# A change to a kernel

A Trainium2 kernel in raw Bass. Each change is traced through the code before it is run; then its result is given, and at the end why.

## The inputs

The reference program's inputs, by name, type and shape:

~~~text
L0_attn_a_x: float32 [8, 512, 128]
L0_attn_a_W_in: float32 [128, 256]
L0_attn_a_b_in: float32 [256]
L0_attn_a_W_gate: float32 [128, 256]
L0_attn_a_b_gate: float32 [256]
L0_attn_a_conv_w: float32 [256, 1, 4]
L0_attn_a_conv_b: float32 [256]
L0_attn_a_A_log: float32 [256, 16]
L0_attn_a_D_skip: float32 [256]
L0_attn_a_W_delta: float32 [256, 256]
L0_attn_a_b_delta: float32 [256]
L0_attn_a_W_B: float32 [256, 16]
L0_attn_a_W_C: float32 [256, 16]
L0_attn_a_W_out: float32 [256, 128]
L0_attn_a_b_out: float32 [128]
L0_attn_b_w_qkv: float32 [128, 384]
L0_attn_b_b_qkv: float32 [384]
L0_attn_b_w_out: float32 [128, 128]
L0_attn_b_b_out: float32 [128]
L0_ffn_wg: float32 [8, 128]
L0_ffn_bg: float32 [8]
L0_ffn_Wgate: float32 [8, 512, 128]
L0_ffn_Wup: float32 [8, 512, 128]
L0_ffn_Wdown: float32 [8, 128, 512]
~~~

## The kernel

This version passes the check below. Parts that the changes do not touch are left out, as marked.

~~~python
import concourse.bass as bass
from concourse import mybir
from contextlib import ExitStack
def hybrid_layer_kernel(nc, x, w_in, b_in, w_gate, b_gate, conv_w, conv_b, a_log, d_skip, w_delta,
                        b_delta, w_b, w_c, ssm_w_out, ssm_b_out, w_qkv, b_qkv, att_w_out, att_b_out,
                        router_w, router_b, ffn_gate, ffn_up, ffn_down, att_consts, moe_consts, out, stages=None):
    fp32 = mybir.dt.float32
    bf16 = mybir.dt.bfloat16
    ALU = mybir.AluOpType
    ACT = mybir.ActivationFunctionType
    AX = mybir.AxisListType
    if stages is None:
        stages = ("ssm", "moe", "att", "moe")
    B, L, D = x.shape
    P = 128
    T = B * L // P
    TB = L // P
# ... lines 18 to 24 left out
    HC = HID // P
    EPS = 1e-5
    TH = T // 2
    NB = (2 * P * TH + E * (P - 1)) // P
# ... lines 29 to 34 stand in the diff
    DECAYS = 4
    NH = 16
    DH = D // NH
    G = 4
    R = NH // G
    STRIDE, WINDOW = 32, 64
    KS_N = L // STRIDE
    BAND = P + 2 * WINDOW
    reach = [(WINDOW if t == 0 else 0, BAND - (WINDOW if t == TB - 1 else 0)) for t in range(TB)]
    TERMS_Q = (0, 0, 0, 1, 1, 2)
    TERMS_K = (0, 1, 2, 0, 1, 0)
    TR = len(TERMS_Q) * DH
    ctx = ExitStack()
    with ctx:
# ... lines 49 to 52 left out
        ts, ds = bass.ts, bass.ds
        bank = [ctx.enter_context(nc.psum_tensor(f"bank{i}", [P, 512], fp32)) for i in range(2)]
        score = [ctx.enter_context(nc.psum_tensor(f"score{i}", [P, 4, BAND], fp32)) for i in range(2)]
        bank += [score[i // 2][:, 2 * (i % 2):2 * (i % 2) + 2, :].rearrange("p a b -> p (a b)") for i in range(4)]
        bank += [ctx.enter_context(nc.psum_tensor(f"bank{i}", [P, 512], fp32)) for i in range(6, 8)]
        X = sb("X", [P, T, D])
        xnT = sb("xnT", [P, T * P])
        ident = sb("ident", [P, P])
        ones_row = sb("ones_row", [1, P])
        stats = sb("stats", [P, T, 6])
        mv = sb("mv", [P, T, 2])
        std = sb("std", [P, T])
        rstd = sb("rstd", [P, T])
        eps_col = sb("eps_col", [P, 1])
        zeros = sb("zeros", [P, D])
        xn = sb("xn", [P, 2, TB, D])
# ... lines 69 to 73 left out
        wd_sb = sb("wd_sb", [P, E, HC, D])
        scr = ExitStack()
        def tmp(name, shape, dt=fp32):
            return scr.enter_context(nc.sbuf_tensor(name, shape, dt))
# ... lines 78 to 81 left out
        w_out_sb = tmp("w_out_sb", [P, J, D])
        b_out_row = tmp("b_out_row", [1, D])
# ... lines 84 to 119 left out
        xna = tmp("xna", [P, T, D])
        logits = tmp("logits", [P, TH, E])
        lrank = tmp("lrank", [P, TH, E])
        rest = tmp("rest", [P, TH, E])
        one1 = tmp("one1", [P, TH, E])
# ... lines 125 to 131 stand in the diff
        n_blocks = tmp("n_blocks", [P, E])
        ends = tmp("ends", [P, E])
        starts = tmp("starts", [P, E])
# ... lines 135 to 141 stand in the diff
        expert = tmp("expert", [1, 2, WORDS], mybir.dt.int32)
        mc = tmp("mc", [P, 2 * P + E * TH + TH + NB + E + E])
        xg = tmp("xg", [P, 2, D])
        xgT = tmp("xgT", [P, 2, P])
        sg = tmp("sg", [P, 2, HID])
# ... lines 147 to 153 stand in the diff
            at += n
        before, ones_sq, keep, thresholds, counting, fall, ones_e = mc_parts
        scr.close()
        scr = ExitStack()
        xt = tmp("xt", [P, 2, L])
        wqkv_sb = tmp("wqkv_sb", [P, 3 * D])
        wo_sb = tmp("wo_sb", [P, G, D])
        bo_row = tmp("bo_row", [1, D])
        bqk_sb = tmp("bqk_sb", [P, 2])
        bv_all = tmp("bv_all", [P, NH, DH])
        bv_str = tmp("bv_str", [P, G, DH])
        consts_f = tmp("consts_f", [P, 2 * BAND + L + P])
        consts_b = tmp("consts_b", [P, 2 * BAND + L], bf16)
# ... lines 167 to 170 left out
        ks = tmp("ks", [P, 2, NH // 2, L], bf16)
        va = tmp("va", [P, 2, TB, NH, 32])
        vs_ = tmp("vs_", [P, 2, G, 32])
# ... lines 174 to 179 left out
        pt = tmp("pt", [P, 2, TB * BAND])
# ... lines 181 to 185 left out
        band_q = consts_b[:, 0:BAND]
        band_k = consts_b[:, BAND:2 * BAND]
        far_k = consts_b[:, 2 * BAND:]
        den_pick = consts_f[:, 2 * BAND + L:]
        sorted_x = [nc.dram_tensor(f"sorted_x{c}", (NB * P, D), fp32).ap() for c in range(2)]
        sorted_y = [nc.dram_tensor(f"sorted_y{c}", (NB * P, D), fp32).ap() for c in range(2)]
# ... lines 192 to 199 left out
        s_xt = sem("s_xt")
        s_xnT = sem("s_xnT")
# ... lines 202 to 249 left out
        s_ys = [sem(f"s_ys{p}") for p in range(2)]
        s_yg = [sem(f"s_yg{g}") for g in range(TB)]
        s_a1 = sem("s_a1")
        s_ad = sem("s_ad")
        s_out = sem("s_out")
        a_w = sem("a_w")
        a_cst = sem("a_cst")
        a_wo = sem("a_wo")
        a_xt = sem("a_xt")
# ... lines 259 to 264 left out
        a_v = sem("a_v")
        a_va = sem("a_va")
# ... lines 267 to 289 left out
        def _(sp):
            xv = x.rearrange("b (t p) d -> p (b t) d", p=P)
            for c in range(4):
                sp.dma_start(X[:, ts(c, T // 4), :], xv[:, ts(c, T // 4), :]).then_inc(s_x[c], 16)
            nc_allow = ctx.enter_context(nc.allow_non_contiguous_dma(reason="small per-channel vectors"))
            if "ssm" in stages:
# ... lines 296 to 307 left out
                for r in range(3):
                    loads.append((w_bc_sb[:, :, r, 0:NS], w_b.rearrange("(j p) n -> p j n", p=P)))
                    loads.append((w_bc_sb[:, :, r, NS:2 * NS], w_c.rearrange("(j p) n -> p j n", p=P)))
                assert len(loads) == 18
                for dst, src in loads:
                    sp.dma_start(dst, src).then_inc(s_w, 16)
            if "moe" in stages:
# ... lines 315 to 318 left out
                ]:
                    sp.dma_start(dst, src).then_inc(s_wf, 16)
                sp.wait_ge(s_cst, 3)
                for c in range(2):
                    sp.dma_start(sorted_x[c].rearrange("(n p) d -> p n d", p=P),
                                 zeros[:, None, :].to_broadcast([P, NB, D])).then_inc(s_z, 16)
            def moe_blocks(m, c):
                q = 2 * m + c
                sp.wait_ge(s_sc[c], 16 * 2 * TH * (m + 1))
                def load(j, p):
                    if not (isinstance(j, int) and j < 2):
                        sp.wait_ge(s_tx, q * NB + j - 1)
                    sp.dma_start(xg[:, p, :], sorted_x[c][ts(j, P), :]).then_inc(s_xl[p], 16)
                def store(j, p):
                    sp.wait_ge(s_yb, q * NB + j + 1)
                    sp.dma_start(sorted_y[c][ts(j, P), :], y_sb[:, p, :]).then_inc(s_ys[p], 16)
# ... lines 335 to 337 left out
                with sp.Fori(0, (NB - 3) // 2) as i:
# ... lines 339 to 343 left out
            def moe(k):
                m = stages[:k].count("moe")
                if k and stages[k - 1] == "ssm":
                    sp.wait_ge(s_res, B)
                elif k:
                    sp.wait_ge(a_res, B)
                sp.dma_start(mc[:, :], moe_consts).then_inc(s_mc, 16)
                if m == 0:
                    sp.dma_start(wd_sb[:, :, :, :], ffn_down).then_inc(s_wd, 16)
# ... lines 353 to 360 stand in the diff
                         (bqk_sb[:, :], b_qkv[0:2 * D].rearrange("(c p) -> p c", p=P)),
                         (bv_all[:, :, :], bv.rearrange("(a h d) -> a h d", a=1, h=NH).to_broadcast([P, NH, DH])),
                         (consts_f[:, :], att_consts)]
                for r in range(R):
                    loads.append((bv_str[ts(r, 32), :, :],
                                  bv.rearrange("(g r d) -> r g d", g=G, r=R)[r:r + 1].to_broadcast([32, G, DH])))
                for dst, src in loads:
                    sp.dma_start(dst, src).then_inc(a_w, 16)
                sp.wait_ge(a_cst, 1)
                for r in range(R):
                    sp.dma_start(wo_sb[32 * r:32 * r + DH, :, :],
                                 att_w_out.rearrange("(g r d) n -> r d g n", g=G, r=R)[r]).then_inc(a_wo, 16)
                def stack(b, p):
                    sp.wait_ge(a_sp, 2 * b + 2)
                    if not (isinstance(b, int) and b < 2):
                        sp.wait_ge(a_pv, NH * (b - 1))
                    sp.dma_start(qk_dram[p].rearrange("c t p n -> p c t n"), qk_p[:, :, :, :]).then_inc(a_st, 16)
                    sp.wait_ge(a_st, 16 * b + 16)
                    for c, (dst, terms) in enumerate(((qs, TERMS_Q), (ks, TERMS_K))):
                        for z in range(2):
                            for i, t in enumerate(terms):
                                src = qk_dram[p, c, t].rearrange("(m z d) n -> z d m n", z=2, d=DH)[z]
                                at = 64 * z + DH * i
                                sp.dma_start(dst[at:at + DH, p, :, :], src).then_inc(a_ld[p], 16)
                def stack_max(b, p):
                    sp.wait_ge(a_mp, 2 * b + 2)
                    for z in range(2):
                        for t in range(3):
                            at = 64 * z + TR + t
                            sp.dma_start(qs[at:at + 1, p, :, :], m_p[ts(z, NH // 2), t, :]).then_inc(a_ml[p], 16)
# ... lines 391 to 393 left out
                with sp.Fori(0, (B - 2) // 2) as i:
# ... lines 395 to 397 left out
            for k, stage in enumerate(stages):
                if stage == "moe":
                    moe(k)
                elif stage == "att":
                    attention(k)
            last = stages[-1]
            if last == "moe":
                sp.wait_ge(s_ad, T * stages.count("moe"))
            elif last == "ssm":
                sp.wait_ge(s_res, B)
            else:
                sp.wait_ge(a_res, B)
            ov = out.rearrange("b (t p) d -> p (b t) d", p=P)
            for c in range(4):
                sp.dma_start(ov[:, ts(c, T // 4), :], X[:, ts(c, T // 4), :]).then_inc(s_out, 16)
            sp.wait_ge(s_out, 64)
        @block.gpsimd
        def _(pool):
# ... lines 416 to 432 left out
            def ssm_split_bc(b, p, k):
# ... lines 434 to 436 left out
                elif k == 1:
# ... lines 438 to 446 left out
            def ssm_batch(b, p, last):
                for n in range(NS):
# ... lines 449 to 456 left out
                    if not last and n == 10:
                        ssm_split_bc(b + 1, 1 - p, 0)
                        ssm_split_bc(b + 1, 1 - p, 1)
                    if not last and n == 11:
                        ssm_split_bc(b + 1, 1 - p, 2)
                    if not last and n == 14:
                        ssm_u(b + 1, 1 - p)
            if "ssm" in stages:
# ... lines 465 to 468 left out
                with pool.Fori(0, (B - 2) // 2) as i:
# ... lines 470 to 472 left out
            def moe(m):
                for c in range(2):
# ... lines 475 to 477 left out
                    for t in range(TH):
                        for k in range(2):
                            nc.gpsimd.indirect_dma_start(
                                sorted_x[c], bass.IndirectOffsetOnAxis(ap=row[:, c, k, t:t + 1], axis=0),
                                xna[:, TH * c + t, :], None).then_inc(s_sc[c], 16)
                for c in range(2):
                    q = 2 * m + c
                    for p in range(2):
                        pool.wait_ge(s_ys[p], 16 * OF_PARITY[p] * (q + 1))
# ... lines 487 to 516 stand in the diff
                    pool.wait_ge(a_sa, 2 * b + 2)
                    pool.wait_ge(a_sp, 2 * b + 1)
                    nc.gpsimd.tensor_tensor(qk_p[:, :, 2, :], qk_r[:, :, :], qk_p[:, :, 1, :], ALU.subtract).then_inc(a_sp, 1)
                def att_split_max(b, p):
                    pool.wait_ge(a_ma, 3 * b + 2)
                    nc.gpsimd.tensor_tensor(m_r[:, :], m_f[:, :], m_p[:, 0, :], ALU.subtract).then_inc(a_mp, 1)
# ... lines 523 to 541 stand in the diff
        def _(act):
            def layer_norm(k):
                for c in range(2):
                    act.wait_ge(s_var, 2 * k + c + 1)
                    if k == 0 and c == 0:
                        act.wait_ge(s_cst, 2 if stages[0] == "ssm" else 7)
                    nc.scalar.activation(std[:, ts(c, TH)], mv[:, ts(c, TH), 1], ACT.Sqrt, bias=eps_col[:, :]).then_inc(s_std, 1)
                    for b in range(c * B // 2, (c + 1) * B // 2):
                        act.wait_ge(s_xt, B * k + b + 1)
                        nc.scalar.activation(xnT[:, ts(b, L)], bank[b % 2][:, :], ACT.Copy).then_inc(s_xnT, 1)
                    if stages[k] == "moe":
# ... lines 553 to 558 stand in the diff
                if k in (0, 1):
                    nc.scalar.activation(xz[:, p, k, PAD:], ps[:, :], ACT.Identity,
                                         bias=b_in_sb[:, k:k + 1]).then_inc(s_unita, 1)
                elif k in (2, 3):
# ... lines 563 to 566 left out
                elif k in (4, 5):
                    nc.scalar.activation(lin[:, J + k - 4, :], ps[:, :], ACT.Identity,
                                         bias=conv_b_sb[:, k - 4:k - 3]).then_inc(s_unita, 1)
                elif k == 6:
                    if not (isinstance(b, int) and b == 0):
                        act.wait_ge(s_bcs, 3 * b)
                    nc.scalar.activation(bc_f[:, :], ps[0:96, :], ACT.Copy).then_inc(s_unita, 1)
                    act.wait_ge(s_unita, 9 * b + 7)
                    nc.scalar.activation(bc3[:, p, :], bc_f[:, :], ACT.Copy).then_inc(s_bc, 1)
# ... lines 576 to 586 left out
            def ssm_soft(b, k):
# ... lines 588 to 590 left out
                elif k == 1:
# ... lines 592 to 603 left out
            def ssm_row_b(b, n):
# ... lines 605 to 607 left out
                nc.scalar.activation(b_sb[:, n % ROWS_B, :], bank_b[n % 2][:, :], ACT.Copy).then_inc(s_bcp, 1)
            def ssm_batch(b, p, first, last):
                if first:
                    ssm_row_b(b, 0)
                for n in range(NS):
                    if n + 1 < NS:
                        ssm_row_b(b, n + 1)
                    elif not last:
# ... lines 616 to 623 left out
                    if not last:
                        ssm_prepare(b + 1, 1 - p, n)
            def moe_blocks(m, c):
                base = (2 * m + c) * NB
                def tokens(j, p):
# ... lines 629 to 631 left out
                    nc.scalar.activation(xgT[:, p, :], bank[5][:, 0:P], ACT.Copy).then_inc(s_xgT, 1)
# ... lines 633 to 637 left out
                def turned(j, p):
# ... lines 639 to 641 left out
                    nc.scalar.activation(hidT[:, p, :, :], bank[4][:, :].rearrange("p (c n) -> p c n", c=HC),
                                         ACT.Copy).then_inc(s_ht, 1)
# ... lines 644 to 652 left out
                with act.Fori(1, NB // 2) as i:
# ... lines 654 to 657 left out
            def att_split(b, p):
                act.wait_ge(a_qf, b + 1)
                if not (isinstance(b, int) and b == 0):
                    act.wait_ge(a_st, 16 * b)
# ... lines 662 to 667 stand in the diff
                    act.wait_ge(a_ml[1 - p], 96 * (k + p))
                nc.scalar.activation(m_f[:, :], bank[0][0:NH, :], ACT.Copy).then_inc(a_ma, 1)
                act.wait_ge(a_ma, 3 * b + 1)
                nc.scalar.activation(m_p[:, 0, :], m_f[:, :], ACT.Copy).then_inc(a_ma, 1)
                act.wait_ge(a_mp, 2 * b + 1)
                nc.scalar.activation(m_p[:, 1, :], m_r[:, :], ACT.Copy).then_inc(a_ma, 1)
            def att_exps(b, p):
                def sums(g):
                    act.wait_ge(a_pv, NH * b + R * (g + 1))
                    if not (isinstance(b, int) and b == 0 and g < 2):
                        act.wait_ge(a_on, G * b + g - 1)
                    nc.scalar.activation(ots[:, g % 2, :], bank[6 + g % 2][:, :], ACT.Copy).then_inc(a_ot, 1)
                for h_ in range(NH):
                    g = h_ // R
                    if h_ % R == 0:
                        act.wait_ge(a_tf, G * b + g + 1)
                        if not (isinstance(b, int) and b == 0 and g < 2):
                            act.wait_ge(a_pv, NH * b + R * (g - 1))
                        nc.scalar.activation(pts[:, g % 2, :], bank[1][:, :], ACT.Exp).then_inc(a_ef, 1)
                    act.wait_ge(a_t, NH * b + h_ + 1)
                    if not (isinstance(b, int) and b == 0 and h_ < 2):
                        act.wait_ge(a_pv, NH * b + h_ - 1)
                    nc.scalar.activation(pt[:, h_ % 2, WINDOW:TB * BAND - WINDOW],
                                         score[h_ % 2][:, :, :].rearrange("p a b -> p (a b)")[:, WINDOW:TB * BAND - WINDOW],
                                         ACT.Exp).then_inc(a_e, 1)
                    if h_ >= R + 1 and (h_ - R - 1) % R == 0:
                        sums((h_ - R - 1) // R)
                sums(G - 1)
            for k, stage in enumerate(stages):
                layer_norm(k)
                if stage == "ssm":
# ... lines 699 to 706 left out
                    with act.Fori(0, (B - 2) // 2) as i:
                        ssm_batch(2 * i + 1, 1, False, False)
                        ssm_batch(2 * i + 2, 0, False, False)
                    ssm_batch(B - 1, 1, False, True)
                elif stage == "moe":
# ... lines 712 to 728 stand in the diff
            def layer_norm(k):
                if k == 0:
                    pe.wait_ge(s_cst, 3)
                moe = stages[k] == "moe"
                for b in range(B):
                    p = b % 2
                    pe.wait_ge(s_xn, B * k + b + 1)
                    if B * k + b >= 2:
                        pe.wait_ge(s_xnT, B * k + b - 1)
                    for t in range(TB):
                        src = xna[:, TB * b + t, :] if moe else xn[:, p, t, :]
                        mm = nc.tensor.transpose(bank[p][:, ts(t, P)], src, ident[:, :])
# ... lines 741 to 746 stand in the diff
                pe.wait_ge(s_wf, 16 * 4)
                if c:
                    pe.wait_ge(s_row, 2 * m + c)
                for t in range(TH):
                    mm = nc.tensor.matmul(bank[7][:, ts(t, E)], xnT[:, ts(TH * c + t, P)], rw_sb[:, :], start=True,
# ... lines 752 to 758 left out
            def ssm_unit(b, p, k, part=None):
# ... lines 760 to 762 left out
                elif k == 1:
                    if not (isinstance(b, int) and b == 0):
                        pe.wait_ge(s_unita, 9 * b)
                elif k == 7:
                    if not (isinstance(b, int) and b < 2):
                        pe.wait_ge(s_res, b - 1)
                elif not part:
                    pe.wait_ge(s_unita, 9 * b + (k - 1 if k < 6 else k if k == 6 else 7))
                ps = bank_pre[(k + (k > 5)) % 2]
                xs = xnT[:, ts(b, L)]
                if k < 4:
                    w = w_in_sb if k < 2 else w_gate_sb
                    mm = nc.tensor.matmul(ps[:, :], w[:, ts(k % 2, P)], xs, start=True, stop=True)
                elif k < 6:
# ... lines 777 to 781 left out
                else:
                    pe.wait_ge(s_silu, b + 1)
                    for c in range(J):
                        w = w_bc_sb[:, c, :, :] if k == 6 else w_delta_sb[:, c, ts(k - 7, P)]
# ... lines 786 to 810 left out
            def ssm_out(b, p, last):
                pe.wait_ge(s_gt, b + 1)
                if not last:
# ... lines 814 to 816 left out
                for t in range(TB):
                    nc.tensor.matmul(bank_pre[0][:, ts(t, P)], ones_row[:, :], b_out_row[:, :], start=True, stop=False,
                                     skip_group_check=True)
                    for j in range(J):
                        mm = nc.tensor.matmul(bank_pre[0][:, ts(t, P)], gated[:, j, ts(t, P)], w_out_sb[:, j, :],
                                              start=False, stop=(j == J - 1), skip_group_check=True)
                mm.then_inc(s_op, 1)
            def ssm_batch(b, p, first, last):
# ... lines 825 to 828 left out
                for n in range(NS):
                    if n + 1 < NS:
                        ssm_row_c(b, p, n + 1)
                    elif not last:
# ... lines 833 to 835 left out
                    elif not last:
# ... lines 837 to 839 left out
                    elif not first:
                        ssm_accumulate(b - 1, NS - 1, 1)
                    if not last:
# ... lines 843 to 845 left out
                if last:
                    ssm_accumulate(b, NS - 1, 1)
                    ssm_out(b, p, True)
            def moe_blocks(m, c):
                base = (2 * m + c) * NB
                def experts(i):
                    word = pe.value_load(expert[0:1, c, ds(i, 1)], min_val=0, max_val=E ** DIGITS - 1)
                    return [(word // E ** r) % E for r in range(DIGITS)]
                def tokens(j, p):
                    pe.wait_ge(s_xl[p], 16 * ((2 * m + c) * OF_PARITY[p] + 1) + (j - p) * 8)
# ... lines 856 to 858 left out
                def gate_up(w, out, done, e, p):
                    nc.tensor.matmul(out[:, None, :], xgT[:, p, :], w[:, ds(e, 1), :], start=True, stop=True).then_inc(done, 1)
                def hidden(j, p):
# ... lines 862 to 864 left out
                    for ch in range(HC):
                        mm = nc.tensor.transpose(bank[4][:, ts(ch, P)], hid[:, p, ts(ch, P)], ident[:, :])
# ... lines 867 to 904 left out
            def att_project(b, p):
                pe.wait_ge(a_xt, b + 1)
                if isinstance(b, int) and b == 1:
                    pe.wait_ge(a_qf, 1)
                elif not (isinstance(b, int) and b == 0):
                    pe.wait_ge(a_ot, G * (b - 1))
                for c in range(2):
                    mm = nc.tensor.matmul(bank[6 + c][:, :], wqkv_sb[:, ts(c, D)], xt[:, p, :], start=True, stop=True)
                mm.then_inc(a_qk, 1)
                if not (isinstance(b, int) and b == 0):
                    pe.wait_ge(a_mx, NH * b)
                for t in range(TB):
                    nc.tensor.matmul(bank[2][:, ts(t, P)], xt[:, p, ts(t, P)], wqkv_sb[:, 2 * D:], start=True, stop=True,
                                     skip_group_check=True)
                wv = wqkv_sb[:, 2 * D:].rearrange("p (g r d) -> p r g d", g=G, r=R)
                for r in range(R):
                    mm = nc.tensor.matmul(bank[4][32 * r:32 * r + KS_N, 0:G * DH], xt[:, p, 0:L:STRIDE], wv[:, r, :, :],
                                          start=True, stop=True)
                mm.then_inc(a_v, 1)
            def att_scores(b, p, k):
# ... lines 925 to 938 left out
                for qt in range(TB):
                    lo, hi = reach[qt]
                    for g in range(G):
# ... lines 942 to 947 left out
                        for c in range(2):
                            nc.tensor.matmul(sc[:, 2 * c:2 * c + 2, :], identb[:, :],
                                             band_q[:, None, :].to_broadcast([P, 2, BAND]), start=True, stop=False,
                                             skip_group_check=True)
                        for r in range(R):
                            z, m = r // 2, 2 * g + r % 2
                            k0 = P * qt - WINDOW
                            mm = nc.tensor.matmul(sc[:, r, lo:hi], qs[64 * z:64 * z + TR, p, m, ts(qt, P)],
                                                  ks[64 * z:64 * z + TR, p, m, k0 + lo:k0 + hi], start=False, stop=True,
                                                  skip_group_check=True)
                        mm.then_inc(a_s, 1)
            def att_max(b, p):
                pe.wait_ge(a_mn, b + 1)
                for qt in range(TB):
                    mm = nc.tensor.transpose(bank[0][0:NH, ts(qt, P)], mxn[:, qt, :, :].rearrange("p z m -> p (z m)"), ident[:, :])
                mm.then_inc(a_mt, 1)
            def att_heads(b, p, k, last):
                TM = TR + 3
                def far(g):
                    if g == 0:
                        pe.wait_ge(a_va, b + 1 if last else b + 2)
# ... lines 969 to 971 left out
                    for r in range(R):
                        h_ = R * g + r
                        at = 64 * (h_ % 2)
                        mm = nc.tensor.matmul(bank[1][32 * r:32 * r + KS_N, :], ks[at:at + TM, p, h_ // 2, 0:L:STRIDE],
                                              qs[at:at + TM, p, h_ // 2, :], start=False, stop=True, skip_group_check=True)
                    mm.then_inc(a_tf, 1)
                def near(h_):
# ... lines 979 to 983 left out
                    for c in range(2):
                        nc.tensor.matmul(sc[:, 2 * c:2 * c + 2, :], identb[:, :],
                                         band_k[:, None, :].to_broadcast([P, 2, BAND]), start=True, stop=False,
                                         skip_group_check=True)
                    at = 64 * (h_ % 2)
                    for kt in range(TB):
                        lo, hi = reach[kt]
                        q0 = P * kt - WINDOW
                        mm = nc.tensor.matmul(sc[:, kt, lo:hi], ks[at:at + TM, p, h_ // 2, ts(kt, P)],
# ... lines 993 to 995 left out
                def sums(h_):
                    g, r = h_ // R, h_ % R
# ... lines 998 to 1003 left out
                    for kt in range(TB):
                        lo, hi = reach[kt]
                        q0 = P * kt - WINDOW
                        nc.tensor.matmul(acc[ts(r, 32), q0 + lo:q0 + hi], va[:, p, kt, h_, :],
                                         pt[:, h_ % 2, BAND * kt + lo:BAND * kt + hi], start=(kt == 0), stop=False,
                                         skip_group_check=True)
                    nc.tensor.matmul(acc[ts(r, 32), :], vs_[ts(r, 32), p, g, :], pts[ts(r, 32), g % 2, :],
                                     start=False, stop=True, skip_group_check=True).then_inc(a_pv, 1)
                pe.wait_ge(a_ml[p], 96 * (k + 1))
                for h_ in range(NH):
                    if h_ % R == 0:
                        far(h_ // R)
# ... lines 1016 to 1018 left out
                    if h_ >= R + 2 and (h_ - R - 2) % R == 0:
                        att_spread(b, (h_ - R - 2) // R, last)
                sums(NH - 1)
            def att_spread(b, g, last):
# ... lines 1023 to 1025 left out
                elif g == 0:
                    pe.wait_ge(a_res, b)
                elif g == G - 1 and not last:
# ... lines 1029 to 1032 left out
            def att_out(b):
                pe.wait_ge(a_on, G * (b + 1))
                for t in range(TB):
                    nc.tensor.matmul(bank[0][:, ts(t, P)], ones_row[:, :], bo_row[:, :], start=True, stop=False,
                                     skip_group_check=True)
                    for g in range(G):
                        mm = nc.tensor.matmul(bank[0][:, ts(t, P)], otn[:, g, ts(t, P)], wo_sb[:, g, :], start=False,
                                              stop=(g == G - 1), skip_group_check=True)
                mm.then_inc(a_op, 1)
            def att_step(b, p, k, project=True):
                att_heads(b, p, k, False)
                att_scores(b + 1, 1 - p, k + p)
                att_max(b + 1, 1 - p)
                att_spread(b, G - 1, False)
                if project:
                    att_project(b + 2, p)
                att_out(b)
            for k, stage in enumerate(stages):
                layer_norm(k)
                if stage == "ssm":
                    pe.wait_ge(s_xnT, B * (k + 1))
# ... lines 1054 to 1059 left out
                    with pe.Fori(0, (B - 2) // 2) as i:
                        ssm_batch(2 * i + 1, 1, False, False)
                        ssm_batch(2 * i + 2, 0, False, False)
                    ssm_batch(B - 1, 1, False, True)
                elif stage == "moe":
# ... lines 1065 to 1075 stand in the diff
                    att_step(0, 0, 0)
                    with pe.Fori(0, (B - 4) // 2) as i:
                        att_step(2 * i + 1, 1, i)
                        att_step(2 * i + 2, 0, i + 1)
                    att_step(B - 3, 1, B // 2 - 2)
                    att_step(B - 2, 0, B // 2 - 1, False)
# ... lines 1082 to 1085 left out
        def _(dve):
            vec = nc.vector
            def layer_norm(k, c):
                moe = stages[k] == "moe"
                if k and stages[k - 1] == "ssm":
                    dve.wait_ge(s_res, B)
                elif k and stages[k - 1] == "moe":
                    dve.wait_ge(s_ad, T * stages[:k].count("moe") - (TH if c == 0 else 0))
                elif k:
                    dve.wait_ge(a_res, B)
                for t in range(TH * c, TH * (c + 1)):
                    if k == 0 and t % (T // 4) == 0:
                        dve.wait_ge(s_x[4 * t // T], 16)
                    vec.bn_stats(stats[:, t, :], X[:, t, :]).then_inc(s_lnst, 1)
                dve.wait_ge(s_lnst, T * k + TH * (c + 1))
                for t in range(TH * c, TH * (c + 1)):
                    vs = vec.bn_aggr(mv[:, t, :], stats[:, t, :])
                vs.then_inc(s_var, 1)
                dve.wait_ge(s_std, 2 * k + c + 1)
                vec.reciprocal(rstd[:, ts(c, TH)], std[:, ts(c, TH)]).then_inc(s_rstd, 1)
                dve.wait_ge(s_rstd, 2 * k + c + 1)
                for b in range(c * B // 2, (c + 1) * B // 2):
                    if B * k + b >= 2:
                        dve.wait_ge(s_xt, B * k + b - 1)
                    for t in range(TB):
                        g = b * TB + t
                        dst = xna[:, g, :] if moe else xn[:, b % 2, t, :]
                        vs = vec.tensor_scalar(dst, X[:, g, :], mv[:, g, 0:1], rstd[:, g:g + 1],
                                               ALU.subtract, ALU.mult)
                    vs.then_inc(s_xn, 1)
                if moe:
                    moe_route(stages[:k].count("moe"), c)
# ... lines 1118 to 1134 left out
            def ssm_finish(b, p):
                dve.wait_ge(s_y, NS * (b + 1))
                for j in range(J):
                    vs = vec.scalar_tensor_tensor(out=gated[:, j, :], in0=act_x[:, p, j, :], scalar=d_skip_sb[:, j:j + 1],
                                                  in1=bank_y[j][:, :], op0=ALU.mult, op1=ALU.add)
                vs.then_inc(s_yd, 1)
                dve.wait_ge(s_yd, b + 1)
                vec.tensor_tensor(gated[:, :, :], gated[:, :, :], gate[:, p, :, :], ALU.mult).then_inc(s_gt, 1)
            def ssm_residual(b):
                dve.wait_ge(s_op, b + 1)
                xs = X[:, ts(b, TB), :]
                vec.tensor_tensor(xs, xs, bank_pre[0][:, :].rearrange("p (t d) -> p t d", t=TB), ALU.add).then_inc(s_res, 1)
            def ssm_batch(b, p, first, last):
                for n in range(NS):
# ... lines 1149 to 1158 left out
                    elif not first:
# ... lines 1160 to 1164 left out
                    if not last and n == 13:
                        ssm_dt(b + 1, 1 - p)
                    if not last and n == 11:
                        ssm_parts(b + 1, 1 - p)
                if last:
# ... lines 1170 to 1172 left out
            def moe_route(m, c):
# ... lines 1174 to 1203 left out
                then(vec.reciprocal(pick_w[:, c, 0, :], top[:, 4, :]))
                vec.tensor_tensor(pick_w[:, c, 1, :], top[:, 3, :], pick_w[:, c, 0, :], ALU.mult)
# ... lines 1206 to 1221 left out
                vec.tensor_copy(row[:, c, :, :], row_f[:, :, :])
# ... lines 1223 to 1234 left out
            def moe_add(m, c, t, r):
                n = (2 * m + c) * TH // 2 + r
                for k in range(2):
                    if k:
# ... lines 1239 to 1245 stand in the diff
            def moe_blocks(m, c):
                q = 2 * m + c
                base = q * NB
# ... lines 1249 to 1254 left out
                def result(j, p):
                    dve.wait_ge(s_dn, base + j + 1)
                    if not (q == 0 and isinstance(j, int) and j < 2):
                        dve.wait_ge(s_ys[p], 16 * q * OF_PARITY[p] + (j - p) * 8)
# ... lines 1259 to 1266 left out
                with dve.Fori(0, pairs - adds) as i:
                    for p in range(2):
                        step(2 * i + 4 + p, p)
                if adds:
                    for g in range(TB):
                        dve.wait_ge(s_yg[g], 16 * 2 * TB * q)
                    with dve.Fori(0, adds) as i:
# ... lines 1274 to 1283 left out
            def att_inputs(b, p):
                dve.wait_ge(a_qk, b + 1)
                if not (isinstance(b, int) and b == 0):
                    dve.wait_ge(a_sp, 2 * b)
                vec.tensor_scalar(qk_f[:, 0, :], bank[6][:, :], bqk_sb[:, 0:1], DH ** -0.5, ALU.add, ALU.mult)
                vec.tensor_scalar(qk_f[:, 1, :], bank[7][:, :], bqk_sb[:, 1:2], None, ALU.add).then_inc(a_qf, 1)
                dve.wait_ge(a_v, b + 1)
                if not (isinstance(b, int) and b < 2):
                    dve.wait_ge(a_pv, NH * (b - 1))
                vec.tensor_tensor(va[:, p, :, :, 0:DH], bank[2][:, :].rearrange("p (t h d) -> p t h d", t=TB, h=NH),
                                  bv_all[:, None, :, :].to_broadcast([P, TB, NH, DH]), ALU.add)
                for r in range(R):
                    rows = slice(32 * r, 32 * r + KS_N)
                    vi = vec.tensor_tensor(vs_[rows, p, :, 0:DH], bank[4][rows, 0:G * DH].rearrange("p (g d) -> p g d", g=G),
                                           bv_str[rows, :, :], ALU.add)
                vi.then_inc(a_va, 1)
            def att_maxima(b):
                if not (isinstance(b, int) and b == 0):
                    dve.wait_ge(a_mn, b)
                for z in range(2):
                    dve.wait_ge(a_ss, 2 * b + z + 1)
                    vec.tensor_reduce(mxs[:, :, z, :], bank[z][:, :].rearrange("p (q m k) -> p q m k", q=TB, k=KS_N),
# ... lines 1306 to 1327 left out
            def att_residual(b):
                dve.wait_ge(a_op, b + 1)
                xs = X[:, ts(b, TB), :]
                vec.tensor_tensor(xs, xs, bank[0][:, :].rearrange("p (t d) -> p t d", t=TB), ALU.add).then_inc(a_res, 1)
            def att_step(b, p, inputs=True):
                for g in range(G - 1):
                    att_normalise(b, g)
                att_maxima(b + 1)
                att_normalise(b, G - 1)
# ... lines 1337 to 1343 stand in the diff
                    dve.wait_ge(s_w, 16 * 18)
                    dve.wait_ge(s_cst, 3)
                    for j in range(J):
# ... lines 1347 to 1351 left out
                    ssm_batch(0, 0, True, False)
                    with dve.Fori(0, (B - 2) // 2) as i:
                        ssm_batch(2 * i + 1, 1, False, False)
# ... lines 1355 to 1371 stand in the diff
                    with dve.Fori(0, (B - 4) // 2) as i:
                        att_step(2 * i + 1, 1)
                        att_step(2 * i + 2, 0)
                    att_step(B - 3, 1)
                    att_step(B - 2, 0, False)
                    for g in range(G):
# ... lines 1378 to 1384 stand in the diff
        "L0_attn_b_w_qkv", "L0_attn_b_b_qkv", "L0_attn_b_w_out", "L0_attn_b_b_out", "L0_ffn_wg", "L0_ffn_bg",
        "L0_ffn_Wgate", "L0_ffn_Wup", "L0_ffn_Wdown"]
def kernel(**inputs):
# ... lines 1388 to 1393 left out
    for name in _INS:
# ... lines 1395 to 1397 left out
        elif name == "L0_ffn_Wdown":
# ... lines 1399 to 1401 left out
        args.append(nc.dram_tensor(f"in_{name}_dram", a.shape, _mybir.dt.from_np(a.dtype), kind="ExternalInput").ap())
# ... lines 1403 to 1410 left out
    args.append(nc.dram_tensor("att_consts", consts.shape, _mybir.dt.float32, kind="ExternalInput").ap())
# ... lines 1412 to 1416 left out
    args.append(nc.dram_tensor("moe_consts", routing.shape, _mybir.dt.float32, kind="ExternalInput").ap())
    shape = inputs["L0_attn_a_x"].shape
    args.append(nc.dram_tensor("out_0_dram", shape, _mybir.dt.float32, kind="ExternalOutput").ap())
# ... lines 1420 to 1422 left out
~~~

## The check

Each version is built for the chip and then run in the instruction-level simulator with its race detector on. The run must end, and the outputs must be finite and agree with the reference within bounds. A version can fail by a data race, a semaphore race, a deadlock, NaN or inf, wrong values, a read of memory that it has not written, or a refusal by the build. The simulator fills memory that was never written with NaN and refuses most reads of bytes that still belong to an earlier tile.

## Change 1, to the kernel above

~~~diff
--- before.py
+++ after.py
@@ -29,6 +29,7 @@
     ROUTE_STEPS = 34
     DIGITS = 5
     WORDS = (NB - 3) // (DIGITS - 1) + 1
+    BESIDE = 7600
     OF_PARITY = ((NB + 1) // 2, NB // 2)
     ROWS_B = 4
     LEAD = 4
@@ -125,7 +126,6 @@
         one2 = tmp("one2", [P, TH, E])
         both = tmp("both", [P, TH, E])
         top = tmp("top", [P, 6, TH])
-        pick_w = tmp("pick_w", [P, 2, 2, TH])
         tot = tmp("tot", [P, E, TH])
         upto = tmp("upto", [P, E, TH])
         over = tmp("over", [P, E, TH])
@@ -135,7 +135,6 @@
         place = tmp("place", [P, E, TH])
         placed = tmp("placed", [P, 2, TH, E])
         row_f = tmp("row_f", [P, 2, TH])
-        row = tmp("row", [P, 2, 2, TH], mybir.dt.uint32)
         ended = tmp("ended", [1, NB, E])
         expert_f = tmp("expert_f", [1, 2 + NB])
         word = tmp("word", [1, WORDS])
@@ -147,7 +146,11 @@
         hid = tmp("hid", [P, 2, HID])
         hidT = tmp("hidT", [P, 2, HC, P])
         y_sb = tmp("y_sb", [P, 2, D])
-        yg = tmp("yg", [P, 2, 2, TH, D])
+        yg = [tmp("yg0", [P, 2, TH, D])]
+        beside = tmp("beside", [P, BESIDE])
+        yg.append(tmp("yg1", [P, 2, TH, D]))
+        pick_w = tmp("pick_w", [P, 2, 2, TH])
+        row = tmp("row", [P, 2, 2, TH], mybir.dt.uint32)
         mc_parts, at = [], 0
         for n in (P, P, E * TH, TH, NB, E, E):
             mc_parts.append(mc[:, at:at + n])
@@ -353,8 +356,9 @@
                 for c in range(2):
                     moe_blocks(m, c)
             def attention(k):
-                if k and stages[k - 1] == "moe":
-                    sp.wait_ge(s_ad, T)
+                if k:
+                    for p in range(2):
+                        sp.wait_ge(s_ys[p], 16 * OF_PARITY[p] * 2)
                 sp.wait_ge(s_cst, 7)
                 bv = b_qkv[2 * D:]
                 loads = [(wqkv_sb[:, :], w_qkv), (bo_row[:, :], att_b_out.rearrange("(a n) -> a n", a=1)),
@@ -487,30 +491,11 @@
                     for t in range(TH):
                         for k in range(2):
                             nc.gpsimd.indirect_dma_start(
-                                yg[:, c, k, t, :], None, sorted_y[c],
+                                yg[c][:, k, t, :], None, sorted_y[c],
                                 bass.IndirectOffsetOnAxis(ap=row[:, c, k, t:t + 1], axis=0)).then_inc(s_yg[t // TB], 16)
             if "moe" in stages and stages[0] != "att":
                 moe(0)
             if "att" in stages:
-                if stages[0] == "moe" or stages[:2] == ("ssm", "moe"):
-                    pool.wait_ge(s_ad, T)
-                nc.gpsimd.memset(wo_sb[:, :, :], 0.0).then_inc(a_cst, 1)
-                nc.gpsimd.memset(va[:, :, :, :, :], 0.0).then_inc(a_cst, 1)
-                nc.gpsimd.memset(vs_[:, :, :, :], 0.0).then_inc(a_cst, 1)
-                nc.gpsimd.memset(ks[:, :, :, :], 1.0).then_inc(a_cst, 1)
-                pool.wait_ge(a_cst, 4)
-                nc.gpsimd.memset(va[:, :, :, :, DH:DH + 1], 1.0).then_inc(a_cst, 1)
-                for r in range(R):
-                    nc.gpsimd.memset(vs_[32 * r:32 * r + KS_N, :, :, DH:DH + 1], 1.0).then_inc(a_cst, 1)
-                    pool.wait_ge(a_cst, 6 + r)
-                pool.wait_ge(a_w, 16 * 9)
-                nc.gpsimd.tensor_copy(consts_b[:, :], consts_f[:, 0:2 * BAND + L]).then_inc(a_cst, 1)
-                k_att = stages.index("att")
-                def att_xt(b, p):
-                    if not (isinstance(b, int) and b < 2):
-                        pool.wait_ge(a_v, b - 1)
-                    pool.wait_ge(s_xnT, B * (k_att + 1))
-                    nc.gpsimd.tensor_copy(xt[:, p, :], xnT[:, ts(b, L)]).then_inc(a_xt, 1)
                 def att_split(b, p):
                     pool.wait_ge(a_sa, 2 * b + 1)
                     nc.gpsimd.tensor_tensor(qk_r[:, :, :], qk_f[:, :, :], qk_p[:, :, 0, :], ALU.subtract).then_inc(a_sp, 1)
@@ -523,19 +508,14 @@
                     pool.wait_ge(a_ma, 3 * b + 3)
                     pool.wait_ge(a_mp, 2 * b + 1)
                     nc.gpsimd.tensor_tensor(m_p[:, 2, :], m_r[:, :], m_p[:, 1, :], ALU.subtract).then_inc(a_mp, 1)
-                def att_next(b, p, last=False):
+                def att_next(b, p):
                     att_split(b, p)
-                    if not last:
-                        att_xt(b + 1, 1 - p)
                     att_split_max(b, p)
-                att_xt(0, 0)
                 att_next(0, 0)
                 att_next(1, 1)
-                with pool.Fori(0, (B - 4) // 2) as i:
-                    att_next(2 * i + 2, 0)
-                    att_next(2 * i + 3, 1)
-                att_next(B - 2, 0)
-                att_next(B - 1, 1, True)
+                with pool.Fori(1, B // 2) as i:
+                    att_next(2 * i, 0)
+                    att_next(2 * i + 1, 1)
                 if stages[-1] == "moe":
                     moe(stages.count("moe") - 1)
         @block.scalar
@@ -553,6 +533,9 @@
                         q = 2 * stages[:k].count("moe") + c
                         act.wait_ge(s_df, q + 1)
                         nc.scalar.activation(top[:, 3, :], top[:, 2, :], ACT.Exp).then_inc(s_re, 1)
+                    elif stages[k] == "att" and c == 0:
+                        att_xt(0, 0)
+                        att_split(0, 0)
             def ssm_read(b, p, k):
                 act.wait_ge(s_unit, 9 * b + k + 1)
                 ps = bank_pre[(k + (k > 5)) % 2]
@@ -662,6 +645,11 @@
                 nc.scalar.activation(qk_p[:, :, 0, :], qk_f[:, :, :], ACT.Copy).then_inc(a_sa, 1)
                 act.wait_ge(a_sp, 2 * b + 1)
                 nc.scalar.activation(qk_p[:, :, 1, :], qk_r[:, :, :], ACT.Copy).then_inc(a_sa, 1)
+            def att_xt(b, p):
+                if not (isinstance(b, int) and b < 2):
+                    act.wait_ge(a_v, b - 1)
+                act.wait_ge(s_xnT, B * stages.index("att") + b + 1)
+                nc.scalar.activation(xt[:, p, :], xnT[:, ts(b, L)], ACT.Copy).then_inc(a_xt, 1)
             def att_split_max(b, p, k):
                 act.wait_ge(a_mt, b + 1)
                 if not (isinstance(b, int) and b == 0):
@@ -712,17 +700,22 @@
                     for c in range(2):
                         moe_blocks(stages[:k].count("moe"), c)
                 else:
-                    att_split(0, 0)
+                    att_xt(1, 1)
                     att_split_max(0, 0, 0)
                     att_split(1, 1)
-                    att_exps(0, 0)
-                    att_split_max(1, 1, 0)
-                    with act.Fori(0, (B - 2) // 2) as i:
-                        for p in range(2):
-                            b = 2 * i + 1 + p
-                            att_split(b + 1, p)
-                            att_exps(b, 1 - p)
-                            att_split_max(b + 1, p, i + 1)
+                    def att_step(b, p, i, more=True):
+                        att_exps(b, p)
+                        if more:
+                            att_xt(b + 2, p)
+                        att_split_max(b + 1, 1 - p, i)
+                        if more:
+                            att_split(b + 2, p)
+                    att_step(0, 0, 0)
+                    with act.Fori(0, (B - 4) // 2) as i:
+                        att_step(2 * i + 1, 1, i + 1)
+                        att_step(2 * i + 2, 0, i + 1)
+                    att_step(B - 3, 1, B // 2 - 1)
+                    att_step(B - 2, 0, B // 2 - 1, False)
                     att_exps(B - 1, 1)
         @block.tensor
         def _(pe):
@@ -741,6 +734,10 @@
                     mm.then_inc(s_xt, 1)
                     if moe and b % (B // 2) == B // 2 - 1:
                         moe_route(k, 2 * b // B)
+                    elif stages[k] == "att" and b == B // 2 - 1:
+                        pe.wait_ge(a_w, 16 * 9)
+                        pe.wait_ge(a_cst, 10)
+                        att_project(0, 0)
             def moe_route(k, c):
                 m = stages[:k].count("moe")
                 pe.wait_ge(s_xnT, B * k + (c + 1) * B // 2)
@@ -1065,11 +1062,8 @@
                     for c in range(2):
                         moe_blocks(stages[:k].count("moe"), c)
                 else:
-                    pe.wait_ge(a_w, 16 * 9)
                     pe.wait_ge(a_wo, 16 * R)
-                    pe.wait_ge(a_cst, 10)
                     pe.wait_ge(s_cst, 7)
-                    att_project(0, 0)
                     att_scores(0, 0, 0)
                     att_max(0, 0)
                     att_project(1, 1)
@@ -1239,7 +1233,7 @@
                         dve.wait_ge(s_a1, n + 1)
                     for g in range(2):
                         xs = X[:, ds(TH * c + t + g, 1), :]
-                        vs = vec.scalar_tensor_tensor(out=xs, in0=yg[:, c, k, ds(t + g, 1), :],
+                        vs = vec.scalar_tensor_tensor(out=xs, in0=yg[c][:, k, ds(t + g, 1), :],
                                                       scalar=pick_w[:, c, k, ds(t + g, 1)], in1=xs,
                                                       op0=ALU.mult, op1=ALU.add)
                     vs.then_inc(s_ad if k else s_a1, 2 if k else 1)
@@ -1337,7 +1331,27 @@
                 if inputs:
                     att_inputs(b + 2, p)
                 att_residual(b)
-            layer_norm(0, 0)
+            def att_begin():
+                if stages[0] != "att":
+                    for p in range(2):
+                        dve.wait_ge(s_ys[p], 16 * OF_PARITY[p] * 2)
+                vec.memset(wo_sb[:, :, :], 0.0).then_inc(a_cst, 1)
+                vec.memset(va[:, :, :, :, :], 0.0).then_inc(a_cst, 1)
+                vec.memset(vs_[:, :, :, :], 0.0).then_inc(a_cst, 1)
+                vec.memset(ks[:, :, :, :], 1.0).then_inc(a_cst, 1)
+                dve.wait_ge(a_cst, 4)
+                vec.memset(va[:, :, :, :, DH:DH + 1], 1.0).then_inc(a_cst, 1)
+                for r in range(R):
+                    vec.memset(vs_[32 * r:32 * r + KS_N, :, :, DH:DH + 1], 1.0).then_inc(a_cst, 1)
+                dve.wait_ge(a_w, 16 * 9)
+                vec.tensor_copy(consts_b[:, :], consts_f[:, 0:2 * BAND + L]).then_inc(a_cst, 1)
+                dve.wait_ge(a_cst, 10)
+                att_inputs(0, 0)
+            def begin(k):
+                layer_norm(k, 0)
+                if stages[k] == "att":
+                    att_begin()
+            begin(0)
             for k, stage in enumerate(stages):
                 layer_norm(k, 1)
                 if stage == "ssm":
@@ -1355,17 +1369,14 @@
                         ssm_batch(2 * i + 2, 0, False, False)
                     ssm_batch(B - 1, 1, False, True)
                     if k + 1 < len(stages):
-                        layer_norm(k + 1, 0)
+                        begin(k + 1)
                 elif stage == "moe":
                     for c in range(2):
                         moe_blocks(stages[:k].count("moe"), c)
                     if k + 1 < len(stages):
-                        layer_norm(k + 1, 0)
+                        begin(k + 1)
                     moe_finish(stages[:k].count("moe"))
                 else:
-                    dve.wait_ge(a_w, 16 * 9)
-                    dve.wait_ge(a_cst, 10)
-                    att_inputs(0, 0)
                     att_maxima(0)
                     att_inputs(1, 1)
                     att_step(0, 0)
@@ -1378,7 +1389,7 @@
                         att_normalise(B - 1, g)
                     att_residual(B - 1)
                     if k + 1 < len(stages):
-                        layer_norm(k + 1, 0)
+                        begin(k + 1)
 _INS = ["L0_attn_a_x", "L0_attn_a_W_in", "L0_attn_a_b_in", "L0_attn_a_W_gate", "L0_attn_a_b_gate",
         "L0_attn_a_conv_w", "L0_attn_a_conv_b", "L0_attn_a_A_log", "L0_attn_a_D_skip", "L0_attn_a_W_delta",
         "L0_attn_a_b_delta", "L0_attn_a_W_B", "L0_attn_a_W_C", "L0_attn_a_W_out", "L0_attn_a_b_out",
~~~

### Trace

1. Hunks in order.
- Constant `BESIDE = 7600`.
- `pick_w` and `row` move; `yg` splits into `yg[0]`, filler `beside`, `yg[1]`, with `pick_w` and `row` after it.
- SP `attention`: the `s_ad` wait becomes two `s_ys` waits.
- Pool: gathers index `yg[c]`; the memsets, `consts_b` copy and `att_xt` go; the loop becomes `Fori(1, B // 2)`.
- ACT: `layer_norm` gains `att_xt(0, 0)` and `att_split(0, 0)` after its first half; `att_xt` is new there (`xnT`, `xt`, `a_xt`); the loop is rewritten as `att_step`.
- PE: `att_project(0, 0)` and its `a_w`/`a_cst` waits move into `layer_norm` at b = B/2-1 (banks 6, 7, 2, 4).
- DVE: `moe_add` indexes `yg[c]`; `att_begin` (memsets, copy, `att_inputs(0, 0)`) runs between `layer_norm(k, 0)` and `moe_finish` or `layer_norm(k, 1)`.

2. Addresses. The attention scratch reuses the bytes of the MoE scratch. Does early attention work hit data that `moe_finish` still needs? Those data are `yg[1]`, `pick_w` and `row`, now last in the MoE list. Before them lie `xna`, the routing tiles, the block tiles, `yg[0]` and 7600*4 = 30400 bytes of `beside`. The exact total cannot be formed, since some declarations and constants are left out. The shapes suggest D = 128, L = 512 (TB = 4). Known early attention tiles per partition: `xt` 4096, `wqkv_sb` 1536, `wo_sb` 2048, `bo_row` 512, `bv_all` 512, `bv_str` 128, `consts_f` 4608, `consts_b` 2048, `ks` 16384, `va` 16384, `vs_` 1024. With `qs` like `ks`, and `qk_f`, `qk_r`, `qk_p` near 14 KiB, this is about 80 KB. If B = 8, E = 8 and HID = 512, the MoE prefix is about 58.3 KB plus 30.4 KB, so about 89 KB. That fits but is an estimate; this residual risk stays.

3. `yg[0]`. DVE reads it in `moe_add` for chunk 0, and `layer_norm(k, 0)` waits `s_ad` at `T - TH` before anything of `att_begin`. The DVE memsets of `va`, `vs_`, `ks` therefore follow those reads. ACT writes `qk_p` after `a_qf`, which follows on DVE. SP writes `qs` after `a_sp`, later still. SP's first loads wait on `s_ys` and `s_cst`; could they meet `yg[0]`? Those tiles end near 13.5 KB from the scratch start, while `xna` alone is T*D*4 = 16 KiB at B = 8. They land in `xna`, whose last readers are the scatters (SP waited `s_sc`) and the routing transposes, both before the last stores. Closed under those sizes.

4. `s_ys` waits. SP and DVE require `16 * OF_PARITY[p] * 2`: chunks 0 and 1 of the first MoE, stages being ssm, moe, att, moe. The total per parity is exactly that, the threshold pool already uses with q = 1. Each store follows `s_yb` from DVE, so PE, ACT and DVE work on all blocks precedes it. `y_sb`, `xg` and `hid` are then free.

5. `a_cst`. DVE memsets give 1 to 4, the `va` column 5, four `vs_` strips 9, the copy 10. The overlapping rewrites of ones follow `wait_ge(a_cst, 4)`. The strips are disjoint from each other. The copy reads `consts_f` after `a_w` at 144 = 16*(5+4). `att_inputs(0, 0)` writes `va[..., 0:DH]` after `a_cst` 10. SP wants 1 for `wo_sb`; the first memset is the one that gives it. The Trainium skill says VectorE is strict FIFO. Memset and a cast copy are legal VectorE operations in SBUF.

6. Is there a cycle at the start? DVE in `att_begin` needs `a_w` (SP, after `s_ys` and `s_cst`), then `a_qk` and `a_v` from PE. PE emits the first-half transposes, then needs `a_w`, `a_cst` 10 and `a_xt` 1. ACT gives `a_xt` after its first-half copies, with `s_xnT` its own. ACT then waits `a_qf` 1 from DVE, and `a_sp` 1 from pool. Pool gets there after `moe(0)`, whose last waits are `s_ys`. No edge goes back to the second half of the norm or to `moe_finish`. DVE then performs `moe_finish`, whose gathers pool has issued. Closed.

7. PSUM. PE writes banks 6, 7, 2 and 4; ACT empties banks 0 and 1 of the norm: different banks. Earlier MoE readers of 2 to 7 are ordered by `a_cst` 10, which follows DVE's `s_ys`. Second-half transposes use banks 0 and 1 under `s_xnT`. `att_inputs` reads 6, 7, 2, 4 before later scores: `att_scores(0, 0, 0)` depends on the stacked loads for its operands, but its opening band matmul writes a score bank. Could that hit bank 2 while `va` is being formed? It follows the full second-half norm on PE, whose `s_xn` comes from DVE after `att_inputs(0, 0)`. Closed.

8. ACT `att_xt` order. The skill says ScalarE is FIFO. `att_xt(1, 1)` writes the other slot. For b >= 2 the wait `a_v >= b - 1` covers project b-2, the last reader of that slot. b = 2 needs 1; b = 7 needs 6. PE project b+2 needs `a_xt` b+3, given after `att_exps(b)`; that needs only `att_heads(b)`, earlier on PE. The `s_xnT` wait, B*2+b+1, is already met.

9. ACT loop with B = 8. `att_step(0,0,0)` does exps 0, xt 2, max 1, split 2. The loop i = 0, 1 covers b = 1..4 with max b+1 and k = i+1: max 2 and 3 take k 1, max 4 and 5 take 2. Then b = 5 gives max 6 with k 3 and split 7; b = 6 gives max 7 with k 3 and no more. Exps 7 ends. Each k equals b//2, as before. Pool i = 1..3 gives 2..7 with parity kept; splits 0 and 1 precede.

10. Late tiles. `pt`, `pts`, `ots` and the maxima tiles may overlap `yg[1]`, `pick_w` or `row`. `att_scores(0, ...)` and everything behind it follow the full `layer_norm` on PE, hence DVE's second half, which waits `s_ad` at T. `moe_finish` is then done, and its `yg[1]` waits imply that the gathers finished and `row` was read. Closed.

11. Second MoE. DVE writes `xna` after `a_res` B; SP loads `mc` after `a_res`; pool's gathers follow the second set of stores. ACT's new `xnT` copies follow its own `att_xt` reads. `begin` for a non-attention stage is only `layer_norm`.

12. Weighing. No wait, bank or count fails. The riskiest new access is the early writing of `ks`, `va` and `qs` while `yg[1]` awaits `moe_finish`; `beside = tmp("beside", [P, BESIDE])` closes it by the estimated sizes, leaving a data race as the alternative. The forecast is a pass.

Verdict before the run: it passes the check (chance of passing: 81 in 100).

### Result

The version failed with a data race.

~~~text
PsumBankConflict: PSUM bank conflict (core 0): PE WRITE(bank0) and the earlier Activation READ(bank0) both use PSUM bank 0, partitions 0-31, and nothing orders them: the earlier instruction is Activation instruction #766 and engine PE is only synchronized with Activation instructions through #765.
Prior Instruction I-2918 : ACT Activation wait:S[s_xt]>=23 out=[dt.float32@xnT_set+3072:[[4096, 128], [1, 512]]] in=[dt.float32@bank0_set:[[512, 128], [1, 512]], 0, 1, 0] func=ActivationFunctionType.Copy  update:S[s_xnT]++1
Current Instruction I-6015 :  PE Matmult wait:S[a_va]>=1 out=[dt.float32@bank0_set:[[512, 128], [1, 16]]] in=[dt.bfloat16@ks_set:[[8192, 48], [32, 16]], dt.bfloat16@qs_set:[[8192, 48], [1, 128]]] start_tensor_calc=True stop_tensor_calc=True tile_size=(64, 128) tile_position=(0, 0) 
~~~

## Trying a fix

The prior instruction is ACT's `xnT` copy out of `bank0`: `s_xt` 23 is `B * k + b + 1` with B = 8, k = 2, b = 6. The current one, waiting on `a_va` 1 and reading `ks` and `qs` into 16 columns, is the strided matmul of `att_scores(0, 0, 0)`. PE's last norm wait, at b = 7, asks `s_xnT` 22, so copies 23 (bank 0) and 24 (bank 1) are uncovered. Before, pool's `att_xt` waited for `B * (k_att + 1)` = 24, and PE reached the scores only after `a_xt`. The change gives `a_xt` 1 after the first half, with `B * stages.index("att") + b + 1` = 17. PE must wait for 24 after its second-half transposes. Raising the wait in `att_xt` instead would block ACT before the second half. One wait serves both banks.

~~~diff
--- before.py
+++ after.py
@@ -1063,4 +1063,5 @@
                         moe_blocks(stages[:k].count("moe"), c)
                 else:
+                    pe.wait_ge(s_xnT, B * (k + 1))
                     pe.wait_ge(a_wo, 16 * R)
                     pe.wait_ge(s_cst, 7)
~~~

The wait stands after all eight transposes and before `att_scores(0, 0, 0)`, so both norm banks are drained before attention writes them. ACT needs nothing from the scores for copies 23 and 24, so no cycle arises, and later `s_xnT` increments follow this wait. The early project uses other banks. What remains is a hidden race in the reused scratch bytes, whose sizes are only estimated, or in the reordered ACT loop; a recount of its waits found none. Chance of passing: 84 in 100.

The patched version passed the check.

The pass bears out that the missing order on bank 0 was the fault shown. The wait for 24 cures it and covers bank 1 as well; the patched version was not run on a chip. The early projection stays. The first scores could overlap batch 7's copy, and that is given up. "all eight transposes" is false: there are B = 8 batches of TB transposes. Naming the matmul as part of `att_scores(0, 0, 0)` rests on left-out lines, though the printed order supports it.

## Why change 1 failed

The deciding rule is from the Trainium skill's page on PSUM: a TensorE write and a ScalarE read of one bank and quadrant need an order between them. Two paths gave it before the change: pool's `att_xt`, and ACT's `att_split(0, 0)`, which followed all its norm copies. The second path runs through pool and SP's stacked loads of `qs` and `ks`; that PE waits for those loads in `att_scores` is inferred, since those lines are left out. On a chip an overlap raises `PSUM_COLLISION` and returns wrong data, and an earlier PE write would destroy unread data. How often it would strike was not run.

The trace in hindsight. Step 7 went wrong. It said "its opening band matmul writes a score bank" and closed on "It follows the full second-half norm on PE". That covers bank 2, but the band matmul is not the first write. A matmul on strided `ks` and on `qs` writes bank 0 earlier, which fits the lines of `att_scores` that are left out. `att_maxima` already pointed to it, since it waits `a_ss` and reduces `bank[z][:, :]` for z = 0 and 1. PE having issued its transposes says nothing of ACT having copied them out, and "Second-half transposes use banks 0 and 1 under `s_xnT`" was left uncounted. Step 12's "No wait, bank or count fails" is false for the same reason, and the data race it kept as the alternative was sought in reused SBUF bytes, not in a PSUM bank.

Step 8 noted that the `s_xnT` wait is met, but not that replacing `B * (k_att + 1)` by `+ b + 1` removed the order PE had inherited through `a_xt`. The moved `att_split(0, 0)` removed the second path, and step 6 looked at it only for a cycle. Step 8's "that needs only `att_heads(b)`" is also too narrow: `sums` in `att_exps` waits for `a_on` too, which closed no cycle in the run that passed. Step 9's counts hold. The patched version showed no further fault.

To carry over. When a producer's wait is loosened from a whole phase to one batch, as when a first batch is hoisted into an earlier phase, list the later users of that phase's PSUM banks that relied on the old wait through another semaphore. Count the bank's last reader against the highest value that the new writer has waited for, directly or through another semaphore.
